# A change to a kernel

A Trainium2 kernel in raw Bass for eight cores. Each change is traced through the code before it is run; then its result is given, and at the end why.

## The inputs

From the reference program:

~~~python
kernel_name = 'mk_seq_preln_d1_jaxref_2048_50e964'
def setup_inputs(seed: int = 0):
    np.random.seed(seed)
    _w = jnp.asarray
    def _L0_attn_setup():
        import jax, jax.numpy as jnp
        import numpy as np
        EPS = 1e-06
        def rms_norm(x, weight):
            xf = x.astype(jnp.float32)
            normed = xf * jax.lax.rsqrt(jnp.mean(xf * xf, axis=-1, keepdims=True) + EPS)
            return normed.astype(x.dtype) * weight
        B, S, E = (2, 4096, 2048)
        H, D, M = (16, 128, 1024)
        key = jax.random.key(seed)
        ks = jax.random.split(key, 8)
        std = 0.02
        return {'query_input': jax.random.normal(ks[0], (B, S, E), dtype=jnp.float32), 'W_in': jax.random.normal(ks[1], (H * D, E), dtype=jnp.float32) * std, 'W_q': jax.random.normal(ks[2], (D, D), dtype=jnp.float32) * std, 'W_k': jax.random.normal(ks[3], (D, D), dtype=jnp.float32) * std, 'W_v': jax.random.normal(ks[4], (D, D), dtype=jnp.float32) * std, 'stored_patterns': jax.random.normal(ks[5], (H, M, D), dtype=jnp.float32) * std, 'norm_query_w': jnp.ones((E,), dtype=jnp.float32), 'norm_retrieved_w': jnp.ones((H * D,), dtype=jnp.float32), 'beta': jnp.asarray(1.0, dtype=jnp.float32)}
    _L0_attn_in = _L0_attn_setup()
    def _L0_ffn_setup():
        import jax, jax.numpy as jnp
        import numpy as np
        HIDDEN = 2048
        INTER = 8192
        B, S = (4, 1024)
        def _qmatmul(x, w_int8, scale):
            y = jnp.einsum('bsh,ho->bso', x, w_int8.astype(x.dtype))
            return y * scale
        key = jax.random.key(seed)
        ks = jax.random.split(key, 7)
        x = jax.random.normal(ks[0], (B, S, HIDDEN), dtype=jnp.float32)
        w_gate = jax.random.randint(ks[1], (HIDDEN, INTER), -128, 128, dtype=jnp.int32).astype(jnp.int8)
        w_up = jax.random.randint(ks[2], (HIDDEN, INTER), -128, 128, dtype=jnp.int32).astype(jnp.int8)
        w_down = jax.random.randint(ks[3], (INTER, HIDDEN), -128, 128, dtype=jnp.int32).astype(jnp.int8)
        s_gate = jax.random.uniform(ks[4], (INTER,), dtype=jnp.float32) * 0.02 + 0.001
        s_up = jax.random.uniform(ks[5], (INTER,), dtype=jnp.float32) * 0.02 + 0.001
        s_down = jax.random.uniform(ks[6], (HIDDEN,), dtype=jnp.float32) * 0.02 + 0.001
        return {'x': x, 'w_gate': w_gate, 'w_up': w_up, 'w_down': w_down, 's_gate': s_gate, 's_up': s_up, 's_down': s_down}
    _L0_ffn_in = _L0_ffn_setup()
    _d = {
        "L0_attn_query_input": _L0_attn_in["query_input"],
        "L0_attn_W_in": _L0_attn_in["W_in"],
        "L0_attn_W_q": _L0_attn_in["W_q"],
        "L0_attn_W_k": _L0_attn_in["W_k"],
        "L0_attn_W_v": _L0_attn_in["W_v"],
        "L0_attn_stored_patterns": _L0_attn_in["stored_patterns"],
        "L0_attn_norm_query_w": _L0_attn_in["norm_query_w"],
        "L0_attn_norm_retrieved_w": _L0_attn_in["norm_retrieved_w"],
        "L0_attn_beta": _L0_attn_in["beta"],
        "L0_ffn_w_gate": _L0_ffn_in["w_gate"],
        "L0_ffn_w_up": _L0_ffn_in["w_up"],
        "L0_ffn_w_down": _L0_ffn_in["w_down"],
        "L0_ffn_s_gate": _L0_ffn_in["s_gate"],
        "L0_ffn_s_up": _L0_ffn_in["s_up"],
        "L0_ffn_s_down": _L0_ffn_in["s_down"],
    }
    _x0 = _d["L0_attn_query_input"]
    _d["L0_attn_query_input"] = jax.random.normal(jax.random.fold_in(jax.random.key(seed), 1), (2, 4096, 2048), dtype=_x0.dtype)
    del _x0
    return _d
~~~

## The kernel

This version passes the check below. Parts that the changes do not touch are left out, as marked.

~~~python
import numpy as np
from contextlib import ExitStack
import concourse.bass as bass
import concourse.mybir as mybir
from concourse.bass_utils import run_bass_kernel_spmd
F32 = mybir.dt.float32
BF16 = mybir.dt.bfloat16
I8 = mybir.dt.int8
I32 = mybir.dt.int32
U8 = mybir.dt.uint8
AF = mybir.ActivationFunctionType
ALU = mybir.AluOpType
NCORE = 8
T = 1024
NT = 8
HT = 512
E = 2048
EC = 16
H = 16
D = 128
M = 1024
MC = 8
II = 8192
IC = 64
NQ = 4
EPS_LN = 1e-5
EPS_RMS = 1e-6
# ... lines 28 to 32 left out
O_A = 84480
O_NS = 117248
O_PAT = 125440
O_FUSE = 0
O_SG = 131072
O_NQT = 133632
O_X = 166400
O_T3 = 182784
O_WR = 184832
O_W = 193024
ARENA = 209408
N_HALF = 14
class Lane:
    def __init__(self, sem):
        self.sem = sem
# ... lines 48 to 50 left out
    def wait(self, *toks):
        for tok in toks:
            if tok is None:
                continue
            sem, val = tok
            if self.seen.get(id(sem), 0) >= val:
                continue
            self.seen[id(sem)] = val
            self.ops.append(lambda En, s=sem, v=val: En.wait_ge(s, v))
    def do(self, fn, *toks):
        self.wait(*toks)
        self.ops.append(fn)
    def tick(self, fn, *toks):
        self.wait(*toks)
        self.n += 1
        self.ops.append(lambda En, fn=fn, s=self.sem: fn(En).then_inc(s, 1))
        return (self.sem, self.n)
class Slot:
    def __init__(self, sem):
        self.sem = sem
        self.n = 0
    def dma(self, lane, dst, src, *toks):
        lane.wait(*toks)
        self.n += 16
        lane.ops.append(lambda En, d=dst, s=src, h=self.sem: En.dma_start(out=d, in_=s).then_inc(h, 16))
        return (self.sem, self.n)
def _build_nc():
    nc = bass.Bass("TRN2", target_bir_lowering=False)
    def din(name, shape, dt):
        return nc.dram_tensor(name, shape, dt, kind="ExternalInput").ap()
    x_d = din("x", [NT, 128, E], F32)
    win_d = din("winT", [H, 128, E], F32)
    mats_d = din("mats", [128, 512], F32)
    cols_d = din("cols", [128, 1 + EC + 2 * IC], F32)
    patT_d = din("patT", [H, 128, M], F32)
    wr_d = din("wr", [128, E], F32)
    sd_d = din("sd", [128, E], F32)
    wg_d = din("wg", [IC, 128, E], I8)
    wu_d = din("wu", [IC, 128, E], I8)
    wd_d = din("wd", [NQ, 16, 128, E], I8)
    out_d = nc.dram_tensor("out", [NT, 128, E], F32, kind="ExternalOutput").ap()
    x1sp_d = nc.dram_tensor("x1sp", [NT, 128, E], F32, kind="ExternalOutput").ap()
    ctx = ExitStack()
    with ctx:
        def sb(name, cols, dt):
            return ctx.enter_context(nc.sbuf_tensor(name, [128, cols], dt))
        AR = sb("arena", ARENA, U8)
        ARb = AR.bitcast(BF16)
        ARf = AR.bitcast(F32)
        mats = sb("mats_s", 512, BF16)
        wk, wq, wvT, ident = [mats[:, i * 128:(i + 1) * 128] for i in range(4)]
        gm = wk
        flag = sb("flag_s", 1, I32)
        cols = sb("cols_s", 1 + EC + 2 * IC, F32)
        beta = cols[:, 0:1]
        nqw = cols[:, 1:1 + EC]
        sgc = cols[:, 1 + EC:1 + EC + IC]
        suc = cols[:, 1 + EC + IC:1 + EC + 2 * IC]
        bsig = sb("bsig_s", 1, F32)
        warm = sb("warm_s", 2, F32)
        rs = sb("rs_s", NT * H, F32)
        bns = sb("bns_s", 2 * 24, F32)
        mv1 = sb("mv1_s", NT * 2, F32)
# ... lines 114 to 119 stand in the diff
        ssq = sb("ssq_s", 3 * NT, F32)
        rq = sb("rq_s", NT, F32)
        mv2 = sb("mv2_s", NT * 2, F32)
        r2 = sb("r2_s", NT, F32)
        n2 = sb("n2_s", NT, F32)
        nwa = sb("nwa_s", 8, F32)
        nwb = sb("nwb_s", 8, F32)
        npa = sb("npa_s", 8, F32)
        npb = sb("npb_s", 8, F32)
        def bv(off, n):
            return ARb[:, off // 2: off // 2 + n]
        def fv(off, n):
            return ARf[:, off // 4: off // 4 + n]
        PS = ctx.enter_context(nc.psum_tensor("PS", [128, 4096], F32))
        PSb = PS.bitcast(BF16)
        def sem(name):
            return ctx.enter_context(nc.semaphore(name))
        pe = Lane(sem("pe"))
        act = Lane(sem("act"))
        dve = Lane(sem("dve"))
        pool = Lane(sem("pool"))
# ... lines 141 to 158 stand in the diff
        def layer(safe):
            bank_free = [[] for _ in range(8)]
            xb = [fv(O_X, 2048), fv(O_X + 8192, 2048), fv(O_A + 16384, 2048), fv(O_A + 24576, 2048)]
# ... lines 162 to 168 stand in the diff
            pj = [bv(O_PJ + i * 1024, 512) for i in range(2)]
            A = bv(O_A, NT * E)
            A3 = A.rearrange("p (j c) -> p j c", c=E)
            nqT = [bv(O_NQT + hf * 16384, 8192).rearrange("p (ec t) -> p ec t", t=HT) for hf in range(2)]
            x1T = nqT
            t3 = fv(O_T3, 512)
            aw = [fv(O_T3, 256), fv(O_T3 + 1024, 256)]
            wr = fv(O_WR, 2048)
# ... lines 177 to 187 stand in the diff
            t_ones = dve.tick(lambda En: En.memset(v3[:, :, D:VW], 1.0))
            slots = [(0, h) for h in range(H)]
            slots += [(1, h) for h in [H - 1] + list(range(8, H - 1)) + list(range(8))]
            NS = len(slots)
            w_heads = []
            w_index = []
            for hf, h in slots:
                if not w_heads or w_heads[-1] != h:
                    w_heads.append(h)
                w_index.append(len(w_heads) - 1)
            e_heads = []
            for hf, h in slots:
                if h not in e_heads:
                    e_heads.append(h)
            t_w = {}
            w_done = {}
            t_pat = {}
            pat_done = {}
            def load_w(n):
                if n < len(w_heads) and n not in t_w:
# ... lines 208 to 214 stand in the diff
                t_wr[1] = s_sc.dma(sp, cols[:, 1 + EC:], cols_d[:, 1 + EC:])
            def newton(dst, src, n, tok, eng):
                def op(f, e=eng):
                    def run():
                        tok[0] = e.tick(f, tok[0])
                    return run
                ops = [op(lambda En: En.tensor_scalar(dst.bitcast(I32), src.bitcast(I32), -0.5, 1597463007.0,
                                                      ALU.mult, ALU.add), dve)]
                if eng is dve:
                    ya, yb = nwa[:, 0:n], nwb[:, 0:n]
                    for _ in range(3):
                        ops += [op(lambda En: En.tensor_tensor(ya, dst, dst, ALU.mult)),
                                op(lambda En: En.scalar_tensor_tensor(yb, ya, -0.5, src, ALU.mult, ALU.mult)),
                                op(lambda En: En.scalar_tensor_tensor(dst, yb, 1.5, dst, ALU.add, ALU.mult))]
                else:
                    ya, yb = npa[:, 0:n], npb[:, 0:n]
                    for _ in range(3):
                        ops += [op(lambda En: En.tensor_tensor(ya, dst, dst, ALU.mult)),
                                op(lambda En: En.tensor_tensor(yb, ya, src, ALU.mult)),
                                op(lambda En: En.tensor_scalar(ya, yb, -0.5, 1.5, ALU.mult, ALU.add)),
                                op(lambda En: En.tensor_tensor(dst, ya, dst, ALU.mult))]
# ... lines 236 to 239 left out
            def moments(xt, k, mv, i0, i1, *toks):
                st = bns[:, k * 24:(k + 1) * 24]
                dve.wait(*toks)
                for i in range(i0, i1):
                    t = dve.tick(lambda En, i=i: En.bn_stats(st[:, i * 6:(i + 1) * 6],
                                                             xt[:, i * 512:(i + 1) * 512]))
                if i1 == 4:
                    t = dve.tick(lambda En: En.bn_aggr(mv, st), t)
                return t
            t_c1 = [None] * NT
# ... lines 250 to 260 stand in the diff
            def ln_shift(j, t):
                return dve.tick(lambda En: En.tensor_scalar(c1[:, 4 * j:4 * j + 1], mv1[:, 2 * j:2 * j + 1],
                                                            r1[:, 2 * j + 1:2 * j + 2], -1.0, ALU.mult, ALU.mult), t)
            t_ic2 = [None, None]
            c13 = c1[:].rearrange("p (j c) -> p j c", c=4)
            mv13 = mv1[:].rearrange("p (j c) -> p j c", c=2)
            r13 = r1[:].rearrange("p (j c) -> p j c", c=2)
            def ln_more(j, n):
                i = slice(j, j + n)
                dve.do(lambda En: En.scalar_tensor_tensor(c13[:, i, 1], mv13[:, i, 0], -1.0, r13[:, i, 0],
                                                          ALU.mult, ALU.mult), (dve.sem, dve.n))
                t = dve.tick(lambda En: En.tensor_scalar(c13[:, i, 2], r13[:, i, 0], 1.0, None, ALU.add))
                t = dve.tick(lambda En: En.reciprocal(ic2[:, i], c13[:, i, 2]), t)
                t_ic2[j // 4] = dve.tick(lambda En: En.scalar_tensor_tensor(e2[:, i], ic2[:, i], EPS_LN, ic2[:, i],
                                                                            ALU.mult, ALU.mult), t)
            t_half = {}
            def ln_apply(j, t_nb, parts=1):
                r, c = r1[:, 2 * j:2 * j + 2], c1[:, 4 * j:4 * j + 4]
                w = E // parts
                for i in range(parts):
                    cs = slice(i * w, (i + 1) * w)
                    t_nqs[j] = pool.tick(lambda En, cs=cs: En.tensor_scalar(ns[j % 2][:, cs], xb[j % 4][:, cs], r[:, 1:2],
                                                                            c[:, 0:1], ALU.mult, ALU.add),
                                         t_nb, t_x[j], nsfree[j % 2])
                    t_half[(j, i * w)] = t_nqs[j]
            def transposed(b, src, k0, n, *toks):
                pb = PSb[:, b * 1024: b * 1024 + n * 128]
                pe.wait(*bank_free[b], *toks)
                for i in range(n):
                    f = lambda En, i=i: En.transpose(pb[:, i * 128:(i + 1) * 128],
                                                     src[:, (k0 + i) * 128:(k0 + i + 1) * 128], ident)
                    if i < n - 1:
                        pe.do(f)
# ... lines 294 to 296 left out
            def nqT_part(j, k0, n, b, eng=dve, between=None):
                pb, t = transposed(b, ns[j % 2], k0, n, t_half.get((j, k0 * 128), t_nqs[j]), t_mats)
                if k0 + n == EC:
                    nsfree[j % 2] = t
                hf, o = j // 4, (j % 4) * 128
                if eng is dve:
                    w3 = nqw[:, k0:k0 + n].unsqueeze(2).to_broadcast([128, n, 128])
                    t = dve.tick(lambda En: En.tensor_tensor(nqT[hf][:, k0:k0 + n, o:o + 128], pb, w3, ALU.mult),
                                 t, t_cols)
                else:
                    act.wait(t)
                    for i in range(n):
                        if between is not None and i == n // 2:
                            between()
                        t = act.tick(lambda En, i=i: En.activation(nqT[hf][:, k0 + i, o:o + 128], pb[:, i, :], AF.Identity,
                                                                   scale=nqw[:, k0 + i:k0 + i + 1]))
                bank_free[b] = [t]
# ... lines 314 to 365 stand in the diff
                act.do(lambda En: En.activation(warm[:, 1:2], warm[:, 0:1], AF.Exp), t_warm[0])
                proj_tiles(0, 2)
                nqT_part(3, 0, 8, 2)
                nqT_part(3, 8, 8, 3)
                proj_tiles(2, 3)
# ... lines 371 to 384 stand in the diff
                    ln_apply(j, ln_shift(j, tk[j][0]))
                for j in range(4, NT):
                    b = 2 + 3 * (j - 4)
                    at(b - 2, 0, lambda j=j: load_late(j))
                    at(b, 3, lambda j=j: stats(j, 0, 2))
                    at(b + 1, 0, lambda j=j: stats(j, 2, 4))
                    at(b + 1, 1, lambda j=j: root(j))
                    at(b + 2, 0, lambda j=j: apply(j))
                    at(b + 2, 2, lambda j=j: nqT_part(j, 0, 8, 6))
                    at(b + 3, 2, lambda j=j: nqT_part(j, 8, 8, 6))
                late = [jobs[k] for k in sorted(jobs)]
                late = [f for fs in late for f in fs]
                sums = []
                for j, s, p in ((0, 9, 0), (1, 9, 3), (2, 12, 0), (3, 12, 3)):
                    sums.append(lambda j=j: squares(j, 0, 0, 8, t_A[0]))
                    at(s, p, sums[-1])
                for j, s, p in ((0, 15, 0), (1, 15, 3), (2, 16, 0), (3, 16, 3)):
                    sums.append(lambda j=j: squares(j, 1, 8, 14, t_A[0]))
                    at(s, p, sums[-1])
                return jobs, late, sums
            t_kT = {}
            tg = [None]
# ... lines 407 to 413 stand in the diff
                                                     start=True, stop=True))
                    dst = kT[:, h * M + c * 512: h * M + (c + 1) * 512]
                    src = bank(b)
                else:
                    for i in range(4):
                        mc = (c - 2) * 4 + i
                        f = lambda En, i=i, mc=mc: En.matmul(bank(b, 128, i * 128), pat[:, mc * 128:(mc + 1) * 128],
                                                             wvT, start=True, stop=True)
                        if i < 3:
                            pe.do(f)
                        else:
                            t = pe.tick(f)
                    g = h * MC + (c - 2) * 4
                    dst = v3[:, g:g + 4, 0:D]
# ... lines 428 to 434 stand in the diff
                    t = dve.tick(lambda En: En.tensor_copy(dst, src), t)
                bank_free[b] = [t]
                (t_kT if c < 2 else t_v).setdefault(h, []).append(t)
            t_pj = {}
            def proj(s, k0, k1):
                hf, h = slots[s]
                n = w_index[s]
                if k0 == 0:
                    pe.wait(t_w[n], *bank_free[6])
                w = wb[n % 4]
                for ec in range(k0, k1):
                    if ec % 8 == 0:
                        pe.wait(*t_nqT[hf][ec])
                    f = lambda En, ec=ec: En.matmul(bank(6), w[:, ec * 128:(ec + 1) * 128], nqT[hf][:, ec, :],
                                                    start=(ec == 0), stop=(ec == EC - 1))
                    if ec < EC - 1:
                        pe.do(f)
                if k1 == EC:
                    projected(s, pe.tick(f))
            def projected(s, t):
# ... lines 455 to 458 left out
                t_pj[s] = dve.tick(lambda En: En.tensor_copy(pj[s % 2], bank(6)), t)
                bank_free[6] = [t_pj[s]]
            def proj_tiles(j0, j1):
                pe.wait(t_w[0])
                for ec in range(EC):
                    if ec % 8 == 0:
                        pe.wait(*t_nqT[0][ec][j0:j1])
                    f = lambda En, ec=ec: En.matmul(bank(6, (j1 - j0) * 128, j0 * 128), wb[0][:, ec * 128:(ec + 1) * 128],
                                                    nqT[0][:, ec, j0 * 128:j1 * 128], start=(ec == 0), stop=(ec == EC - 1))
                    if ec < EC - 1 or j1 < 4:
                        pe.do(f)
# ... lines 470 to 472 left out
            def scores(s, p):
                hf, h = slots[s]
                b = 2 * (p % 2)
                pe.wait(t_pj[s], t_kT[h][p // 2], *bank_free[b], *bank_free[b + 1])
                for i in range(2):
                    mc = 2 * p + i
                    f = lambda En, i=i, mc=mc: En.matmul(bank(b + i), kT[:, h * M + mc * 128: h * M + (mc + 1) * 128],
                                                         pj[s % 2], start=True, stop=True)
                    if i == 0:
                        pe.do(f)
                    else:
                        t = pe.tick(f)
                t = act.tick(lambda En: En.activation(eT[s % 2][:, p * 1024:(p + 1) * 1024], bank(b, 1024), AF.Exp), t)
# ... lines 486 to 488 left out
            def scores_max(s, p):
# ... lines 490 to 492 left out
                pe.wait(t_pj[s], *t_kT[h], *bank_free[0], *bank_free[1])
# ... lines 494 to 497 left out
                t = dve.tick(lambda En: En.tensor_reduce(warm[:, 0:1], bank(0, 1024), mybir.AxisListType.X, ALU.max),
                             t, (act.sem, act.n))
                t = dve.tick(lambda En: En.tensor_scalar(warm[:, 1:2], warm[:, 0:1], -1.0, None, ALU.mult), t)
                t = act.tick(lambda En: En.activation(scratch, bank(0, 1024), AF.Exp, bias=warm[:, 1:2]),
                             t, (pe.sem, pe.n))
# ... lines 503 to 509 left out
            def values(s, j):
# ... lines 511 to 513 left out
                if j % 2 == 0:
                    pe.wait(*bank_free[b])
# ... lines 516 to 534 left out
            t_spill = [None] * NT
# ... lines 536 to 554 left out
            def rows_g(hf, banks, eng):
                j0 = hf * 4
                js = [j0 + i for i in range(4)]
# ... lines 558 to 564 left out
                def mean():
                    cs = (0, 1, 2) if hf == 0 else (0, 1)
# ... lines 567 to 580 left out
                def weighted(j, c):
                    cs = slice(c * 256, (c + 1) * 256)
                    tok[("w", c % 2)] = pool.tick(lambda En: En.tensor_tensor(aw[c % 2], A3[:, j, cs], wr[:, cs], ALU.mult),
                                                  t_A[hf], t_wr[0], tok.get(("s", c % 2)))
                def summed_w(j, c):
                    x = xg[j % 3]
                    cs = slice(c * 256, (c + 1) * 256)
                    tok[("s", c % 2)] = dve.tick(lambda En: En.scalar_tensor_tensor(
                        x[:, cs], aw[c % 2], rq[:, j:j + 1], x[:, cs], ALU.mult, ALU.add),
                        t_x[j], t_rq[0], tok[("w", c % 2)])
                    if c % 2 == 1:
                        ended(j, c // 2, tok[("s", 1)])
                def summed(j, c):
                    x = xg[j % 3]
                    cs = slice(c * 512, (c + 1) * 512)
                    t = dve.tick(lambda En: En.scalar_tensor_tensor(
                        t3, A3[:, j, cs], rq[:, j:j + 1], wr[:, cs], ALU.mult, ALU.mult), t_rq[0], t_wr[0], tok.get("t3"))
                    tok["t3"] = dve.tick(lambda En: En.tensor_tensor(x[:, cs], x[:, cs], t3, ALU.add), t_x[j], t)
                    ended(j, c, tok["t3"])
                def ended(j, c, t):
                    tok[(j, c)] = t
                    if c == 3:
                        t_spill[j] = s_spill[j].dma(sp, x1sp_d[j], xg[j % 3], t)
                def stats(j, c):
                    x, st, mv = xg[j % 3], bns[:, (j % 2) * 24:(j % 2) * 24 + 24], mv2[:, 2 * j:2 * j + 2]
                    u = u1[:, 2 * j:2 * j + 1]
                    t = dve.tick(lambda En: En.bn_stats(st[:, c * 6:(c + 1) * 6], x[:, c * 512:(c + 1) * 512]), tok[(j, c)])
                    if c == 3:
                        t = dve.tick(lambda En: En.bn_aggr(mv, st), t)
                        tok[j] = [dve.tick(lambda En: En.tensor_scalar(u, mv[:, 1:2], e2[:, j:j + 1], None, ALU.add), t)]
                def root(j, n):
                    u = u1[:, 2 * j:2 * j + 2 * n].rearrange("p (j c) -> p j c", c=2)[:, :, 0]
                    tok[j][0] = tok[j + n - 1][0]
                    run_all(newton(r2[:, j:j + n], u, n, tok[j], eng))
                    mv = mv2[:, 2 * j:2 * j + 2 * n].rearrange("p (j c) -> p j c", c=2)[:, :, 0]
                    def shift():
                        t = dve.tick(lambda En: En.scalar_tensor_tensor(n2[:, j:j + n], mv, -1.0, r2[:, j:j + n],
                                                                        ALU.mult, ALU.mult), tok[j][0])
                        for i in range(n):
                            tok[j + i] = [t]
                    return shift
                def x1n(j):
                    t_x1n[j] = act.tick(lambda En: En.activation(ns[j % 2], xg[j % 3], AF.Identity,
                                                                 bias=n2[:, j:j + 1], scale=r2[:, j:j + 1]),
                                        tok[j][0], nsfree[j % 2])
                    if j + 3 < NT:
                        load_x(j + 3, t_spill[j], t_x1n[j])
                def x1T_of(j, pos):
                    for k, k0 in enumerate((0, 8)):
# ... lines 630 to 636 stand in the diff
                        for c in range(4):
                            at(p0 + 2 * c + 2, lambda j=j, c=c: stats(j, c))
                        at(p0 + 9, lambda j=j: shifts.update({j: root(j, 1)}))
                        at(p0 + 11, lambda j=j: shifts[j]())
                        at(p1, lambda j=j: x1n(j))
                        x1T_of(j, (p1 + 2, p1 + 4))
                    for j, p0 in ((4, 35), (5, 36), (6, 47), (7, 48)):
                        at(p0, lambda j=j: squares(j, 1, 8, 16, t_A[1]))
                else:
                    for i, j in enumerate(js):
                        p0 = 6 + 6 * i
                        for c in range(4):
                            at(p0 + (0, 0, 2, 2)[c], lambda j=j, c=c: summed(j, c))
                            at(p0 + (3, 3, 4, 4)[c], lambda j=j, c=c: stats(j, c))
                        at(p0 + 5, lambda j=j: root(j, 1)())
                        at(p0 + 8, lambda j=j: x1n(j))
                        x1T_of(j, (p0 + 10, p0 + 12))
                return sorted(plan, key=lambda e: e[0])
            def slow_attention(late, sums):
                for s in range(NS):
# ... lines 657 to 661 left out
                    if hf == 0 and s > 0:
                        for c in range(4):
                            kv(e_heads.index(h), c, dve)
# ... lines 665 to 670 left out
                for j in range(3):
                    load_x(j, t_nqs[NT - 1], pat_done[H - 1])
# ... lines 673 to 676 left out
            def load_late(j):
                t_x[j] = s_x[j % 4].dma(sp, xb[j % 4], x_d[j], t_nqs[j - 4], t_w[max(t_w)])
            jobs, late, sums = second_rows()
# ... lines 680 to 708 left out
            fuse = bv(O_FUSE, IC * T).rearrange("p (ic t) -> p ic t", t=T)
# ... lines 710 to 717 left out
            def load_gu(i):
                if i >= NI:
                    return
                ic = items[i][0]
# ... lines 722 to 730 left out
            def item(i, late=None):
                ic, hfs = items[i]
# ... lines 733 to 740 left out
                for k, (b0, w) in enumerate(((bg, wg), (bu, wu))):
                    pe.wait(t_wg[i][k])
                    for n, hf in enumerate(hfs):
                        pe.wait(*bank_free[b0 + n], *t_x1T[hf])
                        for hc in range(EC):
                            f = lambda En, n=n, hf=hf, hc=hc, b0=b0, w=w: En.matmul(
                                bank(b0 + n), w[:, hc * 128:(hc + 1) * 128], x1T[hf][:, hc, :],
# ... lines 748 to 750 left out
                            else:
                                pe.do(f)
                    if k == 0:
                        t_g = t
# ... lines 755 to 762 left out
                t_s = act.tick(lambda En: En.activation(sg, bank(bg, 512 * nh), AF.Silu, scale=sgc[:, ic:ic + 1]),
                               t_g, t_wr[1], sg_free[z], pv_done[0])
                c0 = hfs[0] * 512
                t = dve.tick(lambda En: En.scalar_tensor_tensor(fuse[:, ic, c0:c0 + 512 * nh], bank(bu, 512 * nh),
                                                                suc[:, ic:ic + 1], sg, ALU.mult, ALU.mult), t_u, t_s, t_wr[1])
                sg_free[z] = t
                for n in range(nh):
                    bank_free[bg + n] = [t_s]
                    bank_free[bu + n] = [t]
                t_fuse[ic] = t
            pv_done = [None]
            def tail_values():
                for j in range(4):
                    values(NS - 1, j)
                pv_done[0] = (pe.sem, pe.n)
            okb = bv(O_ET + 8192, 128)
            cnt = bv(O_ET + 8448, 1)
# ... lines 780 to 786 stand in the diff
                            tf[0], *bank_free[7])
                tf[0] = dve.tick(lambda En: En.tensor_copy(cnt, bank(7, 1)), t)
                bank_free[7] = [tf[0]]
            def check_all():
                t = pe.tick(lambda En: En.matmul(PS[0:1, 7 * 512:7 * 512 + 1], cnt, v3[:, 0, D:D + 1],
                                                 start=True, stop=True), tf[0], *bank_free[7])
                t_flag[0] = dve.tick(lambda En: En.tensor_scalar(flag[0:1, :], PS[0:1, 7 * 512:7 * 512 + 1],
                                                                 float(NT * H * 128), None, ALU.not_equal), t)
                bank_free[7] = [t_flag[0]]
            checks = {N_HALF + 1: check_rows, N_HALF + 2: check_heads, N_HALF + 3: check_all}
            for i in range(NI):
                if i == 0 and not safe:
                    item(0, tail_values)
                else:
                    if i == N_HALF:
                        assert not side
                        t_gend = (dve.sem, dve.n)
                        act.wait(t_gend, t_spill[5], t_x1n[5])
                    item(i)
                    while side and side[0][0] <= 3 * i:
                        side.pop(0)[1]()
                    if not safe and i in checks:
# ... lines 809 to 816 stand in the diff
            NG = NQ * 16
            t_wd = {}
            wd_done = {}
            def load_wd(g):
                if g < NG and g not in t_wd:
                    toks = [wd_done.get(g - 8)]
                    if g < 8:
                        toks += g_end if g < 3 else [h_end]
                    t_wd[g] = s_wd[g % 8].dma(pool, wdb[g % 8], wd_d[g // 16, g % 16], *toks)
            for g in range(8):
                load_wd(g)
            fb = [bg for bg in range(8)]
            jorder = fb[4:] + fb[:4] if (NI - 1) % 2 == 0 else fb[:4] + fb[4:]
            t_xr = {}
            ep = {}
            t_out = {}
            pairs = [(q, j) for q in range(NQ) for j in jorder]
# ... lines 834 to 867 stand in the diff
                    for j in jorder:
                        if g == 0:
                            pe.wait(*bank_free[j])
                        for c in range(4):
                            if j == jorder[-1] and c == 3:
                                wd_done[q * 16 + g] = pe.tick(down(q, g, j, c))
                            else:
                                pe.do(down(q, g, j, c))
# ... lines 876 to 895 stand in the diff
            e.wait(t_flag[0])
        fast = [e.ops for e in lanes]
        for e in lanes:
            e.ops = []
            e.wait(*ends)
        outs_slow = layer(True)
# ... lines 902 to 929 left out
def _prepare(L0_attn_query_input, L0_attn_W_in, L0_attn_W_q, L0_attn_W_k, L0_attn_W_v,
# ... lines 931 to 936 left out
    B, S, E_ = x.shape
    xt = x.reshape(B * S, E_)
    winT = np.ascontiguousarray(f32(L0_attn_W_in).reshape(H, 128, EC, 128).transpose(0, 3, 2, 1)).reshape(H, 128, E)
# ... lines 940 to 942 left out
    cols = np.ascontiguousarray(np.concatenate(
        [np.broadcast_to(f32(L0_attn_beta).reshape(1, 1), (128, 1)), f32(L0_attn_norm_query_w).reshape(EC, 128).T,
         f32(L0_ffn_s_gate).reshape(IC, 128).T, f32(L0_ffn_s_up).reshape(IC, 128).T], axis=1))
# ... lines 946 to 957 left out
        in_maps.append(dict(shared, x=xs))
    return in_maps, (B, S, E_)
def kernel(**inputs):
    in_maps, (B, S, E_) = _prepare(**inputs)
# ... lines 962 to 965 left out
~~~

## The check

Each version is built for the chip and then run in the instruction-level simulator with its race detector on. The run must end, and the outputs must be finite and agree with the reference within bounds. A version can fail by a data race, a semaphore race, a deadlock, NaN or inf, wrong values, a read of memory that it has not written, or a refusal by the build. The simulator fills memory that was never written with NaN and refuses most reads of bytes that still belong to an earlier tile.

## Change 1, to the kernel above

~~~diff
--- before.py
+++ after.py
@@ -114,6 +114,7 @@
         u1 = sb("u1_s", NT * 2, F32)
         r1 = sb("r1_s", NT * 2, F32)
         c1 = sb("c1_s", NT * 4, F32)
+        epc = sb("epc_s", 2, F32)
         ic2 = sb("ic2_s", NT, F32)
         e2 = sb("e2_s", NT, F32)
         ssm = sb("ssm_s", NT, F32)
@@ -141,18 +142,17 @@
         sp = Lane(sem("sp"))
         s_cols = Slot(sem("dcols"))
         s_mats = Slot(sem("dmats"))
-        s_xh = Slot(sem("dxh"))
         s_sc = Slot(sem("dsc"))
         s_x = [Slot(sem("dx%d" % i)) for i in range(4)]
         s_w = [Slot(sem("dw%d" % i)) for i in range(4)]
-        s_pat = [Slot(sem("dp%d" % i)) for i in range(2)]
+        s_pat = [Slot(sem("dp%d" % i)) for i in range(4)]
         s_wr = Slot(sem("dwr"))
         s_spill = [Slot(sem("dsp%d" % i)) for i in range(NT)]
         s_wd = [Slot(sem("dwd%d" % i)) for i in range(8)]
         s_sd = Slot(sem("dsd"))
         s_xg = [Slot(sem("dxg%d" % i)) for i in range(3)]
-        s_xr = [Slot(sem("dxr%d" % i)) for i in range(4)]
-        s_out = [Slot(sem("dout%d" % i)) for i in range(4)]
+        s_xr = [Slot(sem("dxr%d" % i)) for i in range(8)]
+        s_out = [Slot(sem("dout%d" % i)) for i in range(9)]
         def bank(b, n=512, at=0):
             return PS[:, b * 512 + at: b * 512 + at + n]
         t_flag = [None]
@@ -162,7 +162,7 @@
             xg = [fv(O_X, 2048), fv(O_X + 8192, 2048), fv(O_PAT, 2048)]
             ns = [bv(O_NS, 2048), bv(O_NS + 4096, 2048)]
             wb = [bv(O_W + i * 4096, 2048) for i in range(4)]
-            patb = [bv(O_PAT + i * 2048, 1024) for i in range(2)]
+            patb = [bv(O_PAT + i * 2048, 1024) for i in range(4)]
             kT = bv(O_KT, 16384)
             v3 = bv(O_V, H * MC * VW).rearrange("p (g c) -> p g c", c=VW)
             eT = [bv(O_ET + i * 8192, 4096) for i in range(2)]
@@ -177,11 +177,11 @@
             t_x = [None] * NT
             t_cols = s_cols.dma(act, cols[:, 0:1 + EC], cols_d[:, 0:1 + EC])
             t_mats = s_mats.dma(pool, mats[:], mats_d)
-            t_xh = s_xh.dma(sp, xb[0][:, 0:1024], x_d[0][:, 0:1024])
-            t_x[0] = s_x[0].dma(sp, xb[0][:, 1024:E], x_d[0][:, 1024:E])
-            for j in range(1, 4):
+            for j in range(4):
                 t_x[j] = s_x[j].dma(sp, xb[j], x_d[j])
             t_warm = [dve.tick(lambda En: En.memset(warm[:], 1.0))]
+            dve.do(lambda En: En.memset(epc[:, 0:1], EPS_LN))
+            t_epc = dve.tick(lambda En: En.memset(epc[:, 1:2], EPS_RMS * EPS_LN))
             t_warm[0] = act.tick(lambda En: En.activation(warm[:, 1:2], warm[:, 0:1], AF.Sigmoid), t_warm[0])
             t_bsig = act.tick(lambda En: En.activation(bsig[:], beta, AF.Sigmoid), t_cols)
             t_warm[0] = act.tick(lambda En: En.sqrt(warm[:, 1:2], warm[:, 0:1]), t_warm[0])
@@ -208,7 +208,7 @@
                     t_w[n] = s_w[n % 4].dma(pool, wb[n % 4], win_d[w_heads[n]], w_done.get(n - 4))
             def load_pat(n):
                 if n < H and n not in t_pat:
-                    t_pat[n] = s_pat[n % 2].dma(pool, patb[n % 2], patT_d[e_heads[n]], pat_done.get(n - 2))
+                    t_pat[n] = s_pat[n % 4].dma(pool, patb[n % 4], patT_d[e_heads[n]], pat_done.get(n - 4))
             t_wr = [None, None]
             def load_wr():
                 t_wr[0] = s_wr.dma(sp, wr, wr_d, t_w[max(t_w)])
@@ -250,11 +250,10 @@
             t_nqs = [None] * NT
             nsfree = [None, None]
             t_nqT = [{0: [], 8: []}, {0: [], 8: []}]
-            def ln_in(j, i0=0, i1=4, loaded=None):
+            def ln_in(j, i0=0, i1=4):
+                return moments(xb[j % 4], j % 2, mv1[:, 2 * j:2 * j + 2], i0, i1, t_x[j])
+            def radicands(j, t):
                 u, mv = u1[:, 2 * j:2 * j + 2], mv1[:, 2 * j:2 * j + 2]
-                t = moments(xb[j % 4], j % 2, mv, i0, i1, loaded or t_x[j])
-                if i1 < 4:
-                    return None
                 dve.do(lambda En: En.tensor_scalar(u[:, 0:1], mv[:, 1:2], EPS_LN, None, ALU.add), t)
                 return dve.tick(lambda En: En.tensor_scalar(u[:, 1:2], mv[:, 1:2], 1.0 + EPS_RMS,
                                                             EPS_RMS * EPS_LN, ALU.mult, ALU.add), t)
@@ -314,52 +313,58 @@
                 t_nqT[hf][k0].append(t)
             def first_rows():
                 t_s = [None] * 4
+                def root(j):
+                    t_s[j] = act.tick(lambda En: En.activation(r1[:, 2 * j + 1:2 * j + 2], mv1[:, 2 * j + 1:2 * j + 2],
+                                                               AF.Sqrt, bias=epc[:, 1:2], scale=1.0 + EPS_RMS),
+                                      t_s[j], t_epc)
                 def inverse(j):
-                    u = u1[:, 2 * j:2 * j + 2]
-                    t_s[j] = dve.tick(lambda En: En.reciprocal(u, u), (dve.sem, dve.n))
-                def root(j):
-                    t_s[j] = act.tick(lambda En: En.sqrt(r1[:, 2 * j:2 * j + 2], u1[:, 2 * j:2 * j + 2]), t_s[j])
+                    r = r1[:, 2 * j + 1:2 * j + 2]
+                    t_s[j] = dve.tick(lambda En: En.reciprocal(r, r), t_s[j])
+                def roots(n):
+                    return act.tick(lambda En: En.activation(r13[:, 0:n, 0], mv13[:, 0:n, 1], AF.Sqrt, bias=epc[:, 0:1]),
+                                    (dve.sem, dve.n))
                 def apply(j):
                     ln_apply(j, ln_shift(j, t_s[j]), 2)
                 def turn(n):
                     pe.wait(t_mats)
                     for _ in range(n):
                         pe.do(lambda En: En.matmul(bank(6, 384), ident, mats[:, 128:512], start=True, stop=True))
-                ln_in(0, 0, 2, t_xh)
-                ln_in(0, 2, 4)
+                def last_roots():
+                    root(3)
+                    t_r0[0] = roots(4)
+                t_s[0] = ln_in(0)
+                root(0)
                 inverse(0)
-                root(0)
                 apply(0)
                 pool.wait(t_x[2])
                 load_pat(0)
                 load_w(0)
-                nqT_part(0, 0, 8, 0, act)
+                t_s[1] = ln_in(1)
+                nqT_part(0, 0, 8, 0, act, lambda: root(1))
+                nqT_part(0, 8, 8, 1, act)
                 t_g = pe.tick(lambda En: En.matmul(bank(7, 128), wk, wq, start=True, stop=True), t_mats)
-                ln_in(1)
+                tg[0] = act.tick(lambda En: En.activation(gm, bank(7, 128), AF.Identity, scale=bsig[:, 0:1]),
+                                 t_g, t_bsig)
+                bank_free[7] = [tg[0]]
+                ln_in(2, 0, 1)
                 inverse(1)
-                root(1)
-                nqT_part(0, 8, 8, 1, act)
-                ln_in(2, 0, 1)
                 apply(1)
-                ln_in(2, 1, 4)
+                t_s[2] = ln_in(2, 1, 4)
+                nqT_part(1, 0, 8, 2, act, lambda: root(2))
+                ln_in(3, 0, 1)
                 inverse(2)
-                nqT_part(1, 0, 8, 2, act, lambda: root(2))
-                nqT_part(1, 8, 8, 3, act)
-                turn(6)
-                ln_in(3, 0, 1)
                 apply(2)
                 load_pat(1)
                 load_w(1)
-                ln_in(3, 1, 4)
+                t_s[3] = ln_in(3, 1, 4)
+                nqT_part(1, 8, 8, 3, act, last_roots)
+                turn(6)
                 inverse(3)
-                root(3)
                 apply(3)
+                load_pat(2)
                 load_w(2)
-                nqT_part(2, 0, 8, 0, act)
-                tg[0] = dve.tick(lambda En: En.tensor_scalar(gm, bank(7, 128), bsig[:, 0:1], None, ALU.mult),
-                                 t_g, t_bsig)
-                bank_free[7] = [tg[0]]
-                nqT_part(2, 8, 8, 1)
+                nqT_part(2, 0, 8, 0)
+                nqT_part(2, 8, 8, 1, act)
                 turn(2)
                 kv(0, 0, act, 4)
                 kv(0, 1, act, 5)
@@ -371,14 +376,21 @@
                 proj_tiles(3, 4)
                 kv(0, 2, dve, 7)
                 kv(0, 3, act, 4)
+                load_pat(3)
                 load_w(3)
+            t_r0 = [None]
+            def first_more():
+                t = dve.tick(lambda En: En.reciprocal(r13[:, 0:4, 0], r13[:, 0:4, 0]), t_r0[0])
+                ln_more(0, 4)
             def second_rows():
-                jobs = {(1, 0): [lambda: ln_more(0, 4)], (14, 0): [lambda: ln_more(4, 4)], (11, 0): [load_wr]}
+                jobs = {(1, 0): [first_more], (14, 0): [lambda: ln_more(4, 4)], (11, 0): [load_wr]}
                 def at(s, p, f):
                     jobs.setdefault((s, p), []).append(f)
                 tk = {}
                 def stats(j, i0, i1):
-                    tk[j] = [ln_in(j, i0, i1)]
+                    t = ln_in(j, i0, i1)
+                    if i1 == 4:
+                        tk[j] = [radicands(j, t)]
                 def root(j):
                     run_all(newton(r1[:, 2 * j:2 * j + 2], u1[:, 2 * j:2 * j + 2], 2, tk[j], pool))
                 def apply(j):
@@ -407,7 +419,7 @@
             t_v = {}
             def kv(n, c, eng, b=7):
                 h = e_heads[n]
-                pat = patb[n % 2]
+                pat = patb[n % 4]
                 pe.wait(t_pat[n], tg[0], *bank_free[b])
                 if c < 2:
                     t = pe.tick(lambda En: En.matmul(bank(b), gm, pat[:, c * 512:(c + 1) * 512],
@@ -428,7 +440,7 @@
                     src = bank(b).rearrange("p (g d) -> p g d", d=D)
                 if c == 3:
                     pat_done[n] = t
-                    load_pat(n + 2)
+                    load_pat(n + 4)
                 if eng is act:
                     t = act.tick(lambda En: En.activation(dst, src, AF.Copy), t)
                 else:
@@ -630,7 +642,7 @@
                         at(pos[k], lambda k0=k0: x1T_part(hf, j, k0, banks[(k0 // 8) % len(banks)]))
                 shifts = {}
                 if hf == 0:
-                    for j, p0, p1 in zip(js, (6, 17, 28, 39), (19, 28, 40, 51)):
+                    for j, p0, p1 in zip(js, (6, 17, 28, 39), (20, 28, 40, 51)):
                         for c in range(8):
                             at(p0 - 1 + c, lambda j=j, c=c: weighted(j, c))
                             at(p0 + c, lambda j=j, c=c: summed_w(j, c))
@@ -780,7 +792,7 @@
             tf = [None]
             def check_rows():
                 ok = fv(O_ET + 8704, 128)
-                t = dve.tick(lambda En: En.tensor_scalar(ok, rs[:], 2.0 ** -60, None, ALU.is_ge), pv_done[0])
+                t = dve.tick(lambda En: En.tensor_scalar(ok, rs[:], 2.0 ** 60, None, ALU.is_ge), pv_done[0])
                 tf[0] = dve.tick(lambda En: En.scalar_tensor_tensor(okb, rs[:], 2.0 ** 60, ok, ALU.is_le, ALU.mult), t)
             def check_heads():
                 t = pe.tick(lambda En: En.matmul(bank(7, 1), okb, v3[:, 0, D:D + 1], start=True, stop=True),
@@ -809,8 +821,8 @@
                         checks[i]()
             sdt = fv(O_WR, 2048)
             wdb = [bv(O_X + i * 4096, 2048) for i in range(3)] + [bv(O_NQT + i * 4096, 2048) for i in range(5)]
-            xr = [fv(O_NQT + 20480 + i * 2048, 512) for i in range(4)]
-            ob = [fv(O_X + 12288, 512), fv(O_X + 14336, 512), fv(O_NQT + 28672, 512), fv(O_NQT + 30720, 512)]
+            xr = [fv(O_W + i * 2048, 512) for i in range(8)]
+            ob = [fv(O_X + 12288, 512), fv(O_X + 14336, 512)] + [fv(O_NQT + 20480 + i * 2048, 512) for i in range(6)]
             h_end = up_done[NI - 1]
             g_end = t_x1n[5:] + t_spill[5:]
             t_sd = s_sd.dma(sp, sdt, sd_d, t_gend)
@@ -834,34 +846,37 @@
             def load_xr(k):
                 if k < len(pairs):
                     q, j = pairs[k]
-                    t_xr[k] = s_xr[k % 4].dma(act, xr[k % 4], x1sp_d[j][:, q * 512:(q + 1) * 512],
-                                              t_spill[j], ep.get(k - 4), h_end)
-            for k in range(4):
+                    t_xr[k] = s_xr[k % 8].dma(act, xr[k % 8], x1sp_d[j][:, q * 512:(q + 1) * 512],
+                                              t_spill[j], ep.get(k - 8), h_end)
+            for k in range(8):
                 load_xr(k)
             t_res = {}
             def residual(k):
                 if k < len(pairs) and k not in t_res:
                     j = pairs[k][1]
-                    t_res[k] = act.tick(lambda En: En.activation(xr[k % 4], xr[k % 4], AF.Identity,
+                    t_res[k] = act.tick(lambda En: En.activation(xr[k % 8], xr[k % 8], AF.Identity,
                                                                  bias=c1[:, 4 * j + 1:4 * j + 2],
                                                                  scale=c1[:, 4 * j + 2:4 * j + 3]), t_xr[k])
                 return t_res.get(k)
-            def epilogue(k, t):
+            def epilogue(k, t, a=0, b=512, out=None):
                 q, j = pairs[k]
-                o = ob[k % 4]
-                t = dve.tick(lambda En: En.tensor_tensor(o, bank(j), sdt[:, q * 512:(q + 1) * 512], ALU.mult),
-                             t, t_sd, t_out.get(k - 4), h_end, *g_end)
+                o = ob[k % 8][:, a:b]
+                cs = slice(q * 512 + a, q * 512 + b)
+                t = dve.tick(lambda En: En.tensor_tensor(o, bank(j, b - a, a), sdt[:, cs], ALU.mult),
+                             t, t_sd, t_out.get(k - 8), h_end, *g_end)
                 bank_free[j] = [t]
-                t = dve.tick(lambda En: En.tensor_tensor(o, o, xr[k % 4], ALU.add), t, residual(k))
+                t = dve.tick(lambda En: En.tensor_tensor(o, o, xr[k % 8][:, a:b], ALU.add), t, residual(k))
                 ep[k] = t
-                t_out[k] = s_out[k % 4].dma(sp, out_d[j][:, q * 512:(q + 1) * 512], o, t)
+                t = (out or s_out[k % 8]).dma(sp, out_d[j][:, cs], o, t)
                 residual(k + 1)
-                load_xr(k + 4)
-            def down(q, g, j, c):
+                load_xr(k + 8)
+                return t
+            ends_out = []
+            def down(q, g, j, c, a=0, b=512):
                 ic = g * 4 + c
-                return lambda En: En.matmul(bank(j), fuse[:, ic, j * 128:(j + 1) * 128],
-                                            wdb[(q * 16 + g) % 8][:, c * 512:(c + 1) * 512],
-                                            start=(ic == 0), stop=(ic == IC - 1))
+                return lambda En: En.matmul(bank(j, b - a, a), fuse[:, ic, j * 128:(j + 1) * 128],
+                                            wdb[(q * 16 + g) % 8][:, c * 512 + a:c * 512 + b],
+                                            start=(ic == 0), stop=(ic == IC - 1 and b == 512))
             for q in range(NQ):
                 for g in range(14):
                     pe.wait(t_wd[q * 16 + g], *[t_fuse[g * 4 + c] for c in range(4)])
@@ -876,20 +891,23 @@
                     load_wd(q * 16 + g + 8)
                 pe.wait(t_wd[q * 16 + 14], t_wd[q * 16 + 15], *t_fuse[56:])
                 for k, j in enumerate(jorder):
-                    for g in (14, 15):
-                        for c in range(4):
-                            if g == 15 and c == 3:
-                                t = pe.tick(down(q, g, j, c))
-                            else:
-                                pe.do(down(q, g, j, c))
-                    epilogue(q * 8 + k, t)
+                    halves = ((0, 256, s_out[7]), (256, 512, s_out[8])) if q * 8 + k == 31 else ((0, 512, None),)
+                    for a, b, out in halves:
+                        for g in (14, 15):
+                            for c in range(4):
+                                if g == 15 and c == 3:
+                                    t = pe.tick(down(q, g, j, c, a, b))
+                                else:
+                                    pe.do(down(q, g, j, c, a, b))
+                        t_out[q * 8 + k] = epilogue(q * 8 + k, t, a, b, out)
+                        ends_out.append(t_out[q * 8 + k])
                 wd_done[q * 16 + 14] = t
                 wd_done[q * 16 + 15] = t
                 load_wd(q * 16 + 22)
                 load_wd(q * 16 + 23)
-            return [t_out[k] for k in range(len(pairs) - 4, len(pairs))]
+            return ends_out[-9:]
         outs_fast = layer(False)
-        slots_all = [s_cols, s_sc, s_mats, s_wr, s_sd, s_xh] + s_x + s_w + s_pat + s_spill + s_wd + s_xg + s_xr + s_out
+        slots_all = [s_cols, s_sc, s_mats, s_wr, s_sd] + s_x + s_w + s_pat + s_spill + s_wd + s_xg + s_xr + s_out
         ends = [(e.sem, e.n) for e in (pe, act, dve, pool, sp) if e.n] + [(e.sem, e.n) for e in slots_all]
         lanes = (pe, act, dve, pool, sp)
         for e in lanes:
~~~

### Trace

1. The hunks, in order.
- New SBUF tensor `epc` [128, 2] fp32.
- `s_xh` removed; `s_pat` 2 to 4, `s_xr` 4 to 8, `s_out` 4 to 9 semaphores.
- `patb` grows to four 2048-byte buffers from O_PAT.
- x tile 0 loads in one DMA; two memsets fill `epc`, token `t_epc`.
- `load_pat` rotates over 4.
- `ln_in` split into moments and `radicands`.
- `first_rows`: Sqrt with bias `epc` on ScalarE, then reciprocal on VectorE; `gm` written by ScalarE from bank 7; `load_pat(2)`.
- `load_pat(3)`, `first_more`, `t_r0`.
- `kv` uses `patb[n % 4]` and `load_pat(n + 4)`.
- `rows_g`: p1 of tile 0 moves 19 to 20.
- `check_rows`: lower bound 2^-60 becomes 2^60.
- `xr` moves to O_W (8 buffers), `ob` becomes 8 buffers.
- `load_xr`, `residual`, `epilogue` rotate over 8; `epilogue` and `down` take column ranges.
- Pair 31 is split into two column halves; the return is `ends_out[-9:]`.

2. The threshold. `ok = rs >= 2^60` and `okb = (rs <= 2^60) * ok` is 1 only where rs equals 2^60, so okb is 0 for ordinary row sums. `check_all` then compares a count of 0 with `NT * H * 128` by `not_equal`, and `flag` becomes 1. The lanes wait on `t_flag[0]`, and `layer(True)` is traced behind `e.wait(*ends)`. The branch itself lies in lines left out; as far as printed, the fast layer runs whole and the safe layer, which the flag selects, runs after it. Both layers therefore need tracing. This alters the route and is not in itself a wrong value.

3. `epc` and the first roots. The memset of column 0 is a `do`, that of column 1 a `tick`; `root` waits `t_epc`, and VectorE completes its queue in FIFO order. `roots(4)` waits `(dve.sem, dve.n)`, which at that point is the `bn_aggr` of tile 3, since `t_s[3] = ln_in(3, 1, 4)` precedes `nqT_part(1, 8, 8, 3, act, last_roots)` and the act branch adds no VectorE tick before `between()`. It writes `r13[:, 0:4, 0]`, columns 0, 2, 4, 6; `inverse` touches columns 1, 3, 5, 7. Disjoint. Values: 1/sqrt(var·(1+EPS_RMS) + EPS_RMS·EPS_LN) matches `radicands`. `first_more` waits `t_r0[0]`, and `ln_more` waits `(dve.sem, dve.n)`, the reciprocal just ticked.

4. `bns` reuse. `ln_in(2, 0, 1)` overwrites half 0 after `bn_aggr` of tile 0; `inverse(0)` waited on `root(0)`, which waited on that aggregate. `ln_in(3, 0, 1)` overwrites half 1 after `inverse(1)`, chained the same way. Closed by those waits.

5. `gm` aliases `wk`. ScalarE overwrites it after `t_g`, the matmul that reads `wk`; `kv` waits `tg[0]`. The ScalarE read of bank 7 is recorded in `bank_free[7]`, which `kv(0, 2, dve, 7)` waits. Banks 0 to 3 each pass through `transposed`, which waits `bank_free[b]`. `nqw` on ScalarE is covered by the earlier `t_bsig` wait on `t_cols`.

6. `patb` bytes. O_PAT = 125440; four buffers end at 133632 = O_NQT, no overrun. `xg[2] = fv(O_PAT, 2048)` covers the same 8192 bytes and loads after `pat_done[H - 1]`, the last `kv` matmul; matmuls complete in order, so all four are free. O_SG = 131072 lies inside buffers 2 and 3, as it lay inside `xg[2]` already, and belongs to the FFN phase. `load_pat(n)`: 0 to 3 have no predecessor, 4 waits `pat_done[0]`, 15 waits `pat_done[11]`; each semaphore has one DMA in flight. On the Pool queue `load_pat(4)` now precedes `load_pat(3)`, waiting on a PE tick that needs nothing later from Pool.

7. `xr` at O_W = 193024: 8 × 2048 ends at 209408 = ARENA. The gate and up loads of the FFN weight buffers are in lines left out. Every `load_xr` waits `h_end = up_done[NI - 1]`, the last up projection, and `ep.get(k - 8)`. `ob[2..7]` span O_NQT + 20480 to + 32768, after `wdb[7]`, and the epilogue waits `h_end` and `t_out.get(k - 8)`. `residual(k + 1)` finds `t_xr[k + 1]` set for k = 0, 15 and 30.

8. Pair 31, by hand: q = 3, k = 7, j = `jorder[7]`.
- Half (0, 256): PE issues eight matmuls into bank j columns 0 to 255, the last ticks t1.
- `epilogue(31, t1, 0, 256)`: VectorE `tensor_tensor(o, bank(j, 256, 0), ...)` waits t1 and sets `bank_free[j] = [t]`.
- Half (256, 512): `pe.do(down(q, g, j, c, 256, 512))` follows at once, writing bank j columns 256 to 511 on all 128 partitions.

Does PE wait for the VectorE read? The only `pe.wait(*bank_free[j])` in this loop nest sits under `if g == 0`, which is past; `pe.do` and `pe.tick` here carry no tokens. So after t1 the VectorE read of bank j and eight matmul writes into bank j run with nothing between them. The Trainium skill, "PSUM — Partial Sum Buffer", states that two engines on one bank and quadrant collide even at disjoint columns, that the reader mostly gets wrong data, and that guards go by bank, not address. Each matmul streams 256 columns, so the eight cover the time of the read. This is an unordered PSUM bank conflict, present in every run of the fast layer.

9. Flags in the split. No matmul there has `start` (ic 56 to 63), so the bits set at ic = 0 to 55 hold and both halves accumulate. The first half ends without `stop`, as `b == 512` fails; the skill gives `last_mm` no effect on hardware. A read of the first half happens with the group still open; the skill allows a synchronised partial read, which this one is not with respect to the second half.

10. Output semaphores. Half 1 uses `s_out[7]` after its multiply waited `t_out[23]`; half 2 uses `s_out[8]` and writes `ob[7][:, 256:512]`, disjoint from half 1's DMA source. `residual(31)` is cached and runs once. `ends_out` has 33 entries; the last nine cover `s_out[0..8]`. `ends` lists all slots, each used.

11. Remaining places. The shift 19 to 20 puts `x1n(0)` later than `shifts[0]` at 17 and its transposes at 22 and 24, before `x1n(2)` reuses `ns[0]` under `nsfree`. In the safe layer `late` is sorted by key, so `first_more` still comes first; the caller is left out.

12. Weighing. Steps 3 to 7, 10 and 11 close on printed waits. The forced safe route of step 2 could expose faults in unprinted lines, but it runs after the fast layer. The first fault on the printed lines is step 8: the VectorE read of bank `jorder[7]` against the second half's matmuls. The forecast is a data race by PSUM bank conflict at pair 31; a detector that tracks only bytes would let it pass.

Verdict before the run: it fails with a data race (chance of passing: 30 in 100).

### Result

The version failed with a data race.

~~~text
PsumBankConflict: PSUM bank conflict (core 0): DVE READ(PS) and the earlier PE WRITE(PS) both use PSUM bank 7, partitions 0-31, and nothing orders them: the earlier instruction is PE instruction #8403 and engine DVE is only synchronized with PE instructions through #8395.
Prior Instruction I-9157 :  PE Matmult out=[dt.float32@PS_set+3840:[[4096, 128], [1, 256]]] in=[dt.bfloat16@arena_set+76800:[[104704, 128], [1, 256]], dt.bfloat16@arena_set+65408:[[104704, 128], [1, 128]]] start_tensor_calc=False stop_tensor_calc=True tile_size=(128, 128) tile_position=(0, 0)  update:S[pe]++1
Current Instruction I-22537 : DVE TensorTensor out=[dt.float32@arena_set+41088:[[52352, 128], [1, 256]]] in=[dt.float32@PS_set+3584:[[4096, 128], [1, 256]], dt.float32@arena_set+47744:[[52352, 128], [1, 256]]] op=AluOpType.mult  update:S[dve]++1
~~~

## Trying a fix

Step 8 found this. The DVE read at PS+3584 is bank 7's first half; PE #8403 at PS+3840 ends the second half, eight matmuls past #8395, the counted one. PE must wait on `bank_free[j]` before each half, which keeps the split.

~~~diff
--- before.py
+++ after.py
@@ -894,4 +894,5 @@
                     halves = ((0, 256, s_out[7]), (256, 512, s_out[8])) if q * 8 + k == 31 else ((0, 512, None),)
                     for a, b, out in halves:
+                        pe.wait(*bank_free[j])
                         for g in (14, 15):
                             for c in range(4):
~~~

The first epilogue sets `bank_free[j]` to its VectorE read, so PE starts the second half only after it; other pairs repeat a wait already met. That read needs nothing later from PE, so no cycle arises. It now happens before any `stop`, which the simulator may refuse, and the forced safe layer rests on left-out lines. Both layers share the patched loop, and these two risks are what keeps the chance moderate. Chance of passing: 72 in 100.

The patched version stopped with an error in the simulator.

~~~text
RuntimeError: Attempt to read from psum tensor PS but that data is in the middle of an accumulation group. 
~~~

### A second try, on top of the first

The first fault is gone, but the patch fell short: ordering exposed the risk named in its forecast. The message now refuses a read of PS inside an accumulation group; it names no instruction. For pair 31, `down` sets `stop` only when `b == 512`, so the eight matmuls of columns 0 to 255 close nothing, and the ordered VectorE multiply of `bank(j, 256, 0)` reads them open. The group was started on all 512 columns. A repair can close the whole group before either read. A `stop` on the first half would leave the second half adding after it, within one bank. Full-width matmuls, followed by the two half epilogues, avoid that and keep the split multiplies, output DMAs and semaphores. The added PE wait is then superfluous.

~~~diff
--- before.py
+++ after.py
@@ -893,12 +893,11 @@
                 for k, j in enumerate(jorder):
                     halves = ((0, 256, s_out[7]), (256, 512, s_out[8])) if q * 8 + k == 31 else ((0, 512, None),)
+                    for g in (14, 15):
+                        for c in range(4):
+                            if g == 15 and c == 3:
+                                t = pe.tick(down(q, g, j, c))
+                            else:
+                                pe.do(down(q, g, j, c))
                     for a, b, out in halves:
-                        pe.wait(*bank_free[j])
-                        for g in (14, 15):
-                            for c in range(4):
-                                if g == 15 and c == 3:
-                                    t = pe.tick(down(q, g, j, c, a, b))
-                                else:
-                                    pe.do(down(q, g, j, c, a, b))
                         t_out[q * 8 + k] = epilogue(q * 8 + k, t, a, b, out)
                         ends_out.append(t_out[q * 8 + k])
~~~

Every group now starts and stops on the same 512 columns, and both half multiplies wait the tick of its last matmul, so neither the bank conflict nor the open group remains. No matmul follows into that bank in the same layer before the next wait on `bank_free[j]`. The two halves still write disjoint columns and use `s_out[7]` and `s_out[8]`, so `ends_out[-9:]` holds. The remaining risk is the safe layer, which the 2^60 bound forces and which rests partly on left-out lines. Chance of passing: 80 in 100.

The patched version passed the check.

The run confirms that full-width matmuls before both epilogues clear both messages; the patched version was not run on a chip. This cures the fault. It gives up reading columns 0 to 255 while PE computes 256 to 511, and keeps the split multiplies and output DMAs. The range arguments of `down` are now unused. "the safe layer, which the 2^60 bound forces" guesses at left-out lines: the printed lines only show `flag` set.

## Why change 1 failed

Two rules decide the case. The first is in the Trainium skill, "PSUM — Partial Sum Buffer": two engines on one bank and quadrant collide even at disjoint columns. On a chip this raises `PSUM_COLLISION` and the reader can get wrong data (not run).

The second is shown by the first try's run: here the check refused a read of PSUM data whose accumulation group had not stopped. The same page allows a synchronised read of a partial sum on the hardware, so this second refusal is the simulator's.

In the original kernel one condition met both: the read followed the tick of the bank's last matmul, which carried `stop`, and the next writer of the bank waited `bank_free[j]`.

The trace in hindsight. Step 8 decided it. The first message settles step 12's doubt, since the detector reports by bank and quadrant rather than by byte. Step 9 saw the second fault's ground, a first half read with its group open, but judged it only by the hardware's rule; the simulator refused that read once it was ordered.

Step 11 says that `first_more` comes first in `late`, but for j = 4 `at(b - 2, 0, lambda j=j: load_late(j))` has key (0, 0), which sorts before (1, 0), so `load_late(4)` comes first and `first_more` second. This has no bearing on either fault.

Steps 2, 6, 7 and 11 rested in part on left-out lines: the branch on `flag`, the fast layer's load of `xg[2]` (the printed one is in `slow_attention`), the gate and up loads of the FFN weight buffers and the caller of `late`. Step 12's "close on printed waits" is therefore too strong for steps 6, 7 and 11. The patched version keeps the 2^60 threshold of step 2 and passes with it; neither message concerns it.

To carry over. When an accumulation into one PSUM bank is split by columns so that part can be evacuated early, check that the VectorE or ScalarE read waits for the last matmul into that bank and quadrant, or that later matmuls there wait for the read. Disjoint columns of one bank and quadrant still collide. Check also that the group has stopped before the read: here the simulator refused a read in the middle of one, even an ordered read.
